# A change to a kernel

A Trainium2 kernel in raw Bass for eight cores. Each change is traced through the code before it is run; then its result is given, and at the end why.

## The inputs

From the reference program:

~~~python
kernel_name = 'mk_seq_preln_d1_jaxref_1024_f5beac'
def setup_inputs(seed: int = 0):
    np.random.seed(seed)
    _w = jnp.asarray
    def _L0_attn_setup():
        import jax, jax.numpy as jnp
        import numpy as np
        HEADS = 16
        key = jax.random.key(seed)
        k0, k1, k2, k3 = jax.random.split(key, 4)
        B, S, E, D = (4, 2048, 1024, 64)
        return {'x': jax.random.normal(k0, (B, S, E), dtype=jnp.float32), 'Wq': jax.random.normal(k1, (E, D), dtype=jnp.float32) * E ** (-0.5), 'Wk': jax.random.normal(k2, (E, D), dtype=jnp.float32) * E ** (-0.5), 'Wv': jax.random.normal(k3, (E, D), dtype=jnp.float32) * E ** (-0.5)}
    _L0_attn_in = _L0_attn_setup()
    def _L0_ffn_setup():
        import jax, jax.numpy as jnp
        import numpy as np
        DIM = 1024
        def _reference_tuple_inner(x, W_r, W_k, W_v, mu_r, mu_k):
            B, T, C = x.shape
            x_prev = jnp.concatenate([jnp.zeros((B, 1, C), x.dtype), x[:, :-1, :]], axis=1)
            xr = mu_r * x + (1.0 - mu_r) * x_prev
            xk = mu_k * x + (1.0 - mu_k) * x_prev
            r = jax.nn.sigmoid(jnp.einsum('btc,dc->btd', xr, W_r))
            k = jnp.einsum('btc,dc->btd', xk, W_k)
            k_act = jnp.square(jax.nn.relu(k))
            out = r * jnp.einsum('btc,dc->btd', k_act, W_v)
            new_state = x[:, -1, :]
            return (out, new_state)
        key = jax.random.key(seed)
        ks = jax.random.split(key, 6)
        B, T, C = (8, 2048, DIM)
        x = jax.random.normal(ks[0], (B, T, C), dtype=jnp.float32)
        s = 1.0 / np.sqrt(C)
        W_r = jax.random.uniform(ks[1], (C, C), jnp.float32, -s, s)
        W_k = jax.random.uniform(ks[2], (C, C), jnp.float32, -s, s)
        W_v = jax.random.uniform(ks[3], (C, C), jnp.float32, -s, s)
        mu_r = jax.random.uniform(ks[4], (C,), jnp.float32)
        mu_k = jax.random.uniform(ks[5], (C,), jnp.float32)
        return {'x': x, 'W_r': W_r, 'W_k': W_k, 'W_v': W_v, 'mu_r': mu_r, 'mu_k': mu_k}
    _L0_ffn_in = _L0_ffn_setup()
    _d = {
        "L0_attn_x": _L0_attn_in["x"],
        "L0_attn_Wq": _L0_attn_in["Wq"],
        "L0_attn_Wk": _L0_attn_in["Wk"],
        "L0_attn_Wv": _L0_attn_in["Wv"],
        "L0_ffn_W_r": _L0_ffn_in["W_r"],
        "L0_ffn_W_k": _L0_ffn_in["W_k"],
        "L0_ffn_W_v": _L0_ffn_in["W_v"],
        "L0_ffn_mu_r": _L0_ffn_in["mu_r"],
        "L0_ffn_mu_k": _L0_ffn_in["mu_k"],
    }
    _x0 = _d["L0_attn_x"]
    _d["L0_attn_x"] = jax.random.normal(jax.random.fold_in(jax.random.key(seed), 1), (4, 4096, 1024), dtype=_x0.dtype)
    del _x0
    return _d
~~~

## The kernel

This version passes the check below. Parts that the changes do not touch are left out, as marked.

~~~python
import numpy as np
from contextlib import ExitStack
import concourse.bass as bass
import concourse.mybir as mybir
from concourse.bass_utils import run_bass_kernel_spmd
F32 = mybir.dt.float32
BF16 = mybir.dt.bfloat16
AF = mybir.ActivationFunctionType
ALU = mybir.AluOpType
AX = mybir.AxisListType
S = 4096
C = 1024
D = 64
CT = 8
KT = 32
TT = 32
# ... lines 17 to 26 stand in the diff
LN2OUT = list(range(16))
_PROGRAM_CACHE = {}
def unit_order():
    groups = [[], [], [], [], [], [], [], []]
    for kt in range(4):
        for n in range(4):
            groups[n].append((kt, 512 * n, 512))
    for kt in range(4, 8):
        groups[1].append((kt, 0, 1024))
    for kt in range(8, 12):
        groups[2].append((kt, 0, 1024))
    for kt in range(4, 12):
        groups[3].append((kt, 1024, 1024))
    for kt in range(12, 16):
        for i0 in (0, 1024):
            groups[3].append((kt, i0, 1024))
    for kt in range(16, 20):
        for i0 in (0, 1024):
            groups[4].append((kt, i0, 1024))
    for kt in range(16):
        groups[5].append((kt, 2048, 1024))
    for kt in range(16):
        groups[7].append((kt, 3072, 1024))
    for kt in range(16, 20):
        for i0 in (2048, 3072):
            groups[7].append((kt, i0, 1024))
    for kt in range(20, 32):
        for i0 in (0, 1024, 2048, 3072):
            groups[7].append((kt, i0, 1024))
# ... lines 56 to 71 stand in the diff
    NU = len(units)
    g_first = {}
    pieces = {}
# ... lines 75 to 96 left out
    for u in range(NB, NU):
        ready = [k for k in range(KT) if k not in out_pos and last_unit[k] + 4 <= u]
# ... lines 99 to 102 left out
    for kt in range(KT):
        if kt not in out_pos:
            out_pos[kt] = len(out_pos)
    out_seq = sorted(out_pos, key=out_pos.get)
# ... lines 107 to 122 stand in the diff
        sp = e(nc.sbuf_tensor("sp", [128, TOWN], F32))
        nmean2 = e(nc.sbuf_tensor("nmean2", [128, TOWN], F32))
        vpe2 = e(nc.sbuf_tensor("vpe2", [128, TOWN], F32))
        rstd2 = e(nc.sbuf_tensor("rstd2", [128, TOWN], F32))
        nmr2 = e(nc.sbuf_tensor("nmr2", [128, TOWN], F32))
        negm = e(nc.sbuf_tensor("negm", [128, KT], F32))
        ellp = e(nc.sbuf_tensor("ellp", [128, KT * 8], F32))
        ell = e(nc.sbuf_tensor("ell", [128, KT], F32))
        rell = e(nc.sbuf_tensor("rell", [128, KT], F32))
        hx = e(nc.sbuf_tensor("hx", [128, 16], F32))
# ... lines 133 to 148 stand in the diff
        P0, = opens(p0_cm)
# ... lines 150 to 181 stand in the diff
                  nc.sbuf_tensor("tmp", [128, C], F32),
                  nc.sbuf_tensor("out_tok", [128, TOWN, D], F32),
                  nc.sbuf_tensor("rl", [128, 2, 1024], BF16)]
        dxk, rr, ka, tmp, out_tok, rl = [e(cm) for cm in r2b_cm]
        w8 = tmp[:, 0:512].rearrange("p (a d) -> p a d", d=D)
        od8 = tmp[:, 512:1024].rearrange("p (a d) -> p a d", d=D)
        F = [e(nc.psum_tensor(f"F{i}", [128, 1024], F32)) for i in range(2)]
# ... lines 189 to 194 stand in the diff
        closes(tb_cm)
# ... lines 196 to 209 stand in the diff
        D_WV2 = sem("D_WV2")
# ... lines 211 to 231 stand in the diff
        A_EXP = sem("A_EXP")
        V_VS = sem("V_VS")
        P_O = sem("P_O")
# ... lines 235 to 237 left out
        V_ST2 = sem("V_ST2")
# ... lines 239 to 257 left out
        P_H = sem("P_H")
        V_H = sem("V_H")
        G_H = sem("G_H")
# ... lines 261 to 269 stand in the diff
        LN2GRP = [(3, 8), (8, 16), (0, 3)]
        ln2_grp = lambda t_: 0 if 3 <= t_ < 8 else 1 if t_ >= 8 else 2
# ... lines 272 to 277 left out
        FSEQ = []
        for q in range(4):
            FSEQ += [(kind, q, i) for kind in "RKV" for i in range(4)]
        f_at = {p: i for i, p in enumerate(FSEQ)}
        f_unit = lambda *p: F[f_at[p] % 3]
# ... lines 283 to 318 stand in the diff
                             in_=x_in[t_ * 128:(t_ + 1) * 128, :]).then_inc(D_R[t_], 16)
            for s in range(NP2, 5):
                c0 = 16 + 128 * (LN2SEQ[s] % 8)
                sy.wait_ge(A_Z1, s + 1)
                sy.dma_start_transpose(out=z1T[:, :, c0:c0 + 128],
                                       in_=z1[:, s % 2, :]).then_inc(D_T2[s % 2], 16)
            for q in range(4):
                if q < 3:
                    for j in range(4):
# ... lines 328 to 334 left out
                        if q >= 1:
                            sy.wait_ge(V_XK, xk_n(q - 1))
# ... lines 337 to 340 left out
                for j in range(4):
                    t_ = 4 * FBLK[q] + j
                    for h, cs in enumerate(LASTCS if 4 * q + j == 15 else [slice(0, C)]):
                        sy.wait_ge(V_Y, 4 * q + j + 1 + h)
                        sy.dma_start(out=y_out[t_ * 128:(t_ + 1) * 128, cs],
                                     in_=x1[:, t_, cs]).then_inc(D_Y, 16)
# ... lines 347 to 392 stand in the diff
                g.wait_ge(D_R[t_], 16)
                n = 4 * t_
                g.tensor_tensor(fold[:, 0:512], x1[:, t_, 0:512], x1[:, t_, 512:1024],
                                ALU.add).then_inc(G_XF, 1)
                g.wait_ge(G_XF, n + 1)
                g.tensor_tensor(fold[:, 512:768], fold[:, 0:256], fold[:, 256:512],
                                ALU.add).then_inc(G_XF, 1)
                g.wait_ge(G_XF, n + 2)
                g.tensor_tensor(fold[:, 768:896], fold[:, 512:640], fold[:, 640:768],
                                ALU.add).then_inc(G_XF, 1)
# ... lines 403 to 411 left out
            for i in (1, 2):
                a, b = LN2GRP[i]
                g.wait_ge(V_ST2, 7 * i + 6)
# ... lines 415 to 421 left out
            g.wait_ge(V_H, 7)
            g.tensor_tensor(hs[:, 4:5], hs[:, 3:4], mhalf[:, 0:1], ALU.pow).then_inc(G_H, 1)
# ... lines 424 to 540 stand in the diff
                             axis=AX.X).then_inc(V_VS, 1)
                v.wait_ge(V_VS, 3 * kt + 1)
                v.reciprocal(rell[:, kt:kt + 1], ell[:, kt:kt + 1]).then_inc(V_VS, 1)
                v.wait_ge(V_VS, 3 * kt + 2)
                v.tensor_scalar(vs[:, kt * D:(kt + 1) * D], vkt(kt),
                                rell[:, kt:kt + 1], None, ALU.mult).then_inc(V_VS, 1)
# ... lines 547 to 554 left out
            def ln2_stats(i):
# ... lines 556 to 561 left out
                if i:
                    v.wait_ge(V_ST2, n)
                v.scalar_tensor_tensor(w, xf[:, a:b, :], 0.125, o,
                                       ALU.mult, ALU.add).then_inc(V_ST2, 1)
                v.wait_ge(V_ST2, n + 1)
                v.scalar_tensor_tensor(od, bass.AP(so, a, [[TOWN, 128], [1, b - a], [0, D]]),
                                       -1.0 / D, o, ALU.mult, ALU.add).then_inc(V_ST2, 1)
                v.wait_ge(V_ST2, n + 3)
                v.tensor_tensor(w, w, od, ALU.mult).then_inc(V_ST2, 1)
                v.wait_ge(V_ST2, n + 4)
                v.reduce_sum(sp[:, a:b], w, axis=AX.X).then_inc(V_ST2, 1)
# ... lines 573 to 580 stand in the diff
                    v.wait_ge(A_SD, 1)
                    v.reciprocal(rstd2[:, a:b], vpe2[:, a:b]).then_inc(R_ST2, 1)
                v.wait_ge(V_ST2, 7 * i + 7)
                v.wait_ge(R_ST2, i + 1)
                v.tensor_tensor(nmr2[:, a:b], nmean2[:, a:b], rstd2[:, a:b],
                                ALU.mult).then_inc(V_NM, 1)
            def mix_d(c0, w, o, q, n_d):
                v.tensor_tensor(dxk[:, q % 2, :, o:o + w], z1T[:, :, c0:c0 + w],
                                z1T[:, :, c0 - 1:c0 + w - 1], ALU.subtract).then_inc(V_D, 1)
                v.wait_ge(V_D, n_d)
            def mix_r(c0, w, o, q):
                for ct in range(CT):
                    ins = v.scalar_tensor_tensor(
# ... lines 594 to 597 left out
            def mix_k(q):
                c0 = c_blk(q)
                v.wait_ge(V_XR, xr_n(q, 3))
                for ct in range(CT):
                    ins = v.scalar_tensor_tensor(
# ... lines 603 to 661 left out
            for q in range(4):
# ... lines 663 to 717 left out
                    mix_half(q + 1, 1)
                for j in range(0 if q else 3, 4):
# ... lines 720 to 801 stand in the diff
                t.matmul(f[:, 0:512], qk2[0:64, kt * 128:(kt + 1) * 128],
                         qk1[0:64, i0:i0 + 512], start=True, stop=True,
                         skip_group_check=True, tile_position=(0, 0)).then_inc(P_S, 1)
                if w == 1024:
                    t.matmul(f[:, 512:1024], qk1[64:128, kt * 128:(kt + 1) * 128],
                             qk2[64:128, i0 + 512:i0 + 1024], start=True, stop=True,
                             skip_group_check=True, tile_position=(64, 0)).then_inc(P_S, 1)
            def out_mm(kt):
                t.wait_ge(V_VS, 3 * kt + 3)
                for i, t_ in enumerate(LN2OUT):
                    ins = t.matmul(acc[:, t_, :], own_p(kt)[:, t_ * 128:(t_ + 1) * 128],
                                   vs[:, kt * D:(kt + 1) * D],
                                   start=(kt == out_seq[0] and i % 8 == 0), stop=(kt == KT - 1),
                                   skip_group_check=True)
# ... lines 816 to 913 stand in the diff
                    out_mm(out_after[u_])
            for kt in out_seq[len(out_after):]:
                out_mm(kt)
            t.wait_ge(A_EXP, NU)
            for kt in range(KT):
                for h in range(2):
                    ins = t.matmul(F[0][64 * h:64 * h + 64, 0:1],
# ... lines 921 to 923 left out
                                   skip_group_check=True,
                                   tile_position=(0, 64 * h))
                    if kt == KT - 1:
                        ins.then_inc(P_H, 1)
            def T2(s, n, to):
                t.wait_ge(A_Z1, n)
                for ct in range(CT):
                    src = (z1k[:, ct * 128:(ct + 1) * 128] if s == 0
                           else z1[:, s % 2, ct * 128:(ct + 1) * 128])
                    ins = t.transpose(to[:, ct, :], src, ident)
                ins.then_inc(P_T2, 1)
            def f_free(*p):
                if f_at[p] >= 3:
                    kind, q, i = FSEQ[f_at[p] - 3]
# ... lines 938 to 943 left out
            def R(q, j):
# ... lines 945 to 951 left out
                for ct in range(CT):
                    if q == 0 and j == 0:
                        t.wait_ge(V_XR, ct + 1)
                    for hh in range(2):
                        ins = t.matmul(f[:, hh * 512:(hh + 1) * 512],
# ... lines 957 to 979 left out
            def V(q, j):
# ... lines 981 to 984 left out
                if 4 * q + j == 15:
                    for cs in LASTCS:
                        for dt in range(CT):
                            ins = t.matmul(last_f(cs), ka[:, dt, j * 128:(j + 1) * 128],
# ... lines 989 to 993 left out
                for i in range(16):
# ... lines 995 to 997 left out
                    ins = t.matmul(f[:, hh * 512:(hh + 1) * 512],
# ... lines 999 to 1001 left out
                                   skip_group_check=True)
                ins.then_inc(P_F, 1)
            def warm(n):
                for i in range(n):
                    t.matmul(F[1][:, 0:512], ident, qk2[:, 0:512], start=True, stop=True,
                             skip_group_check=True)
# ... lines 1008 to 1015 left out
            for q in range(4):
# ... lines 1017 to 1022 left out
                if q == 0:
                    t.wait_ge(V_C, 2)
                    t.wait_ge(V_H, 3)
                    t.matmul(tf[1][:, 0:16], onesf[:, :], hx[:, :], start=True, stop=True,
                             skip_group_check=True).then_inc(P_H, 1)
        @block.scalar
# ... lines 1029 to 1038 stand in the diff
                    sc.wait_ge(V_MX, g_first[u_] + 1)
                if i0 == 0 and kt >= 20:
                    sc.wait_ge(P_O, out_pos[kt - 4] + 1)
                if i0 < 2048:
                    dst = own_p(kt)[:, i0:i0 + w]
                elif i0 == 2048:
                    dst = junk[:, u_ % 3, :]
                else:
                    dst = junkL[:, u_ % 3, 31 - kt:31 - kt + 1024]
                sc.wait_ge(P_S, ps_after[u_])
# ... lines 1049 to 1065 stand in the diff
            sc.activation(out_tok[:, 3:8, :], acc[:, 3:8, :], AF.Copy).then_inc(A_TOK, 1)
            sc.wait_ge(P_O, KT + 1)
            sc.activation(out_tok[:, 8:16, :], acc[:, 8:16, :], AF.Copy).then_inc(A_TOK, 1)
            sc.activation(out_tok[:, 0:3, :], acc[:, 0:3, :], AF.Copy).then_inc(A_TOK, 1)
            def ln2_apply(s):
# ... lines 1071 to 1079 left out
                sc.activation(z1k[:, :] if s == 0 else z1[:, s % 2, :], x1[:, t_, :],
                              AF.Identity,
                              bias=nmr2[:, t_:t_ + 1],
                              scale=rstd2[:, t_:t_ + 1]).then_inc(A_Z1, 1)
# ... lines 1084 to 1137 left out
def kernel(L0_attn_x, L0_attn_Wq, L0_attn_Wk, L0_attn_Wv,
           L0_ffn_W_r, L0_ffn_W_k, L0_ffn_W_v, L0_ffn_mu_r, L0_ffn_mu_k):
    x = np.ascontiguousarray(np.asarray(L0_attn_x, dtype=np.float32))
    Wq = np.asarray(L0_attn_Wq, dtype=np.float32)
    Wk = np.asarray(L0_attn_Wk, dtype=np.float32)
    Wv = np.asarray(L0_attn_Wv, dtype=np.float32)
    Wr = np.asarray(L0_ffn_W_r, dtype=np.float32)
    Wkf = np.asarray(L0_ffn_W_k, dtype=np.float32)
    Wvf = np.asarray(L0_ffn_W_v, dtype=np.float32)
    mur = np.asarray(L0_ffn_mu_r, dtype=np.float32)
    muk = np.asarray(L0_ffn_mu_k, dtype=np.float32)
# ... lines 1149 to 1161 stand in the diff
    in_maps = []
    for c in range(8):
# ... lines 1164 to 1178 stand in the diff
    for c in range(8):
        b, h = c // 2, c % 2
        y[b, h * 2048:(h + 1) * 2048] = np.asarray(res.results[c]["y_out"])
    return y
~~~

## The check

Each version is built for the chip and then run in the instruction-level simulator with its race detector on. The run must end, and the outputs must be finite and agree with the reference within bounds. A version can fail by a data race, a semaphore race, a deadlock, NaN or inf, wrong values, a read of memory that it has not written, or a refusal by the build. The simulator fills memory that was never written with NaN and refuses most reads of bytes that still belong to an earlier tile. The race detector takes semaphore waits and drains, with what follows from them, as order. Queue order serves between TensorE's matmuls and transposes, except in the row-tile case below; on another engine it does not order a compute instruction's write after an earlier compute instruction's read, whatever the distance. It also counts as data races, when nothing orders them, two engines on one PSUM bank and 32-partition quadrant, reads included; two matmuls from different row tiles of one tiling mode into one bank and quadrant; and two Pool instructions in which different Q7 cores both read or both write the same 16 partitions, the cores being counted from each operand's start partition. A wait on an engine's compute instruction covers its earlier compute instructions. Most reads of SBUF or PSUM bytes last written under another tensor's name are refused, padding included.

## Change 1, to the kernel above

~~~diff
--- before.py
+++ after.py
@@ -17,10 +17,8 @@
 TOWN = 16
 EPS = 1e-5
 RC = 1.0 / C
-NPT = 16
-NA = 12
-NSC = 4
-NF2 = 20
+NX = [1, 1, 1, 1, 2, 2, 4, 4, 4, 4, 4, 4]
+NF2 = 48
 NB = 64
 FBLK = [1, 2, 3, 0]
 LN2SEQ = [3] + list(range(4, 16)) + [0, 1, 2]
@@ -56,16 +54,16 @@
     return groups
 def build_program():
     nc = bass.Bass("TRN2", target_bir_lowering=False)
-    x_in = nc.dram_tensor("x_in", [S, C], F32, kind="ExternalInput").ap()
-    wqk_in = nc.dram_tensor("wqk_in", [128, 8 * 128], F32, kind="ExternalInput").ap()
-    wv_in = nc.dram_tensor("wv_in", [128, 8 * D], F32, kind="ExternalInput").ap()
+    x_in = nc.dram_tensor("x_in", [2048, C], F32, kind="ExternalInput").ap()
+    xt_in = nc.dram_tensor("xt_in", [TT, 128, C], F32, kind="ExternalInput").ap()
+    wqkv_in = nc.dram_tensor("wqkv_in", [128, CT * 192], F32, kind="ExternalInput").ap()
     wr_in = nc.dram_tensor("wr_in", [128, 8 * C], F32, kind="ExternalInput").ap()
     wk_in = nc.dram_tensor("wk_in", [128, 8 * C], F32, kind="ExternalInput").ap()
     wv2_in = nc.dram_tensor("wv2_in", [128, 8 * C], F32, kind="ExternalInput").ap()
     mu_in = nc.dram_tensor("mu_in", [128, 16], F32, kind="ExternalInput").ap()
     xh_in = nc.dram_tensor("xh_in", [128, 8], F32, kind="ExternalInput").ap()
     hmask_in = nc.dram_tensor("hmask_in", [128, 1], F32, kind="ExternalInput").ap()
-    idsw_in = nc.dram_tensor("idsw_in", [128, 256], F32, kind="ExternalInput").ap()
+    id_in = nc.dram_tensor("id_in", [128, 128], F32, kind="ExternalInput").ap()
     y_out = nc.dram_tensor("y_out", [2048, C], F32, kind="ExternalOutput").ap()
     groups = unit_order()
     units = [u for g in groups for u in g]
@@ -107,16 +105,20 @@
     ctx = ExitStack()
     e = ctx.enter_context
     with ctx:
-        idsw = e(nc.sbuf_tensor("idsw", [128, 256], BF16))
+        identf = e(nc.sbuf_tensor("identf", [128, 128], F32))
+        identb = e(nc.sbuf_tensor("identb", [128, 128], BF16))
+        identc = e(nc.sbuf_tensor("identc", [128, 128], BF16))
+        onesb = e(nc.sbuf_tensor("onesb", [128, 128], BF16))
+        wmean = e(nc.sbuf_tensor("wmean", [128, 192], F32))
+        gj = e(nc.sbuf_tensor("gj", [128, 2, 128], BF16))
         mu = e(nc.sbuf_tensor("mu", [128, 16], F32))
         hmask = e(nc.sbuf_tensor("hmask", [128, 1], F32))
         xh = e(nc.sbuf_tensor("xh", [128, 8], F32))
         onesf = e(nc.sbuf_tensor("onesf", [128, 128], F32))
         mhalf = e(nc.sbuf_tensor("mhalf", [128, 2], F32))
         dumb = e(nc.sbuf_tensor("dumb", [128, 4], F32))
-        bnst = e(nc.sbuf_tensor("bnst", [128, 4, 12], F32))
-        ag = e(nc.sbuf_tensor("ag", [128, TT, 2], F32))
         nmean = e(nc.sbuf_tensor("nmean", [128, TT], F32))
+        ssq = e(nc.sbuf_tensor("ssq", [128, TT], F32))
         vpe = e(nc.sbuf_tensor("vpe", [128, TT], F32))
         rstd = e(nc.sbuf_tensor("rstd", [128, TT], F32))
         so = e(nc.sbuf_tensor("so", [128, TOWN], F32))
@@ -133,16 +135,18 @@
         hs = e(nc.sbuf_tensor("hs", [128, 8], F32))
         hz = e(nc.sbuf_tensor("hz", [128, 8], F32))
         junkL = e(nc.sbuf_tensor("junkL", [128, 3, 1024 + KT], BF16))
-        vs = e(nc.sbuf_tensor("vs", [128, KT * D], BF16))
         def opens(cms):
             return [cm.__enter__() for cm in cms]
         def closes(cms):
             for cm in reversed(cms):
                 cm.__exit__(None, None, None)
-        wqk_cm = [nc.sbuf_tensor("wqk", [128, 8, 128], BF16),
-                  nc.sbuf_tensor("wv", [128, 8, D], BF16)]
-        wqk, wv = opens(wqk_cm)
-        closes(wqk_cm)
+        wc_cm = [nc.sbuf_tensor("wqkvc", [128, CT, 194], BF16)]
+        wqkvc, = opens(wc_cm)
+        closes(wc_cm)
+        vs = e(nc.sbuf_tensor("vs", [128, KT * D], BF16))
+        w_cm = [nc.sbuf_tensor("wqkv", [128, CT, 192], BF16)]
+        wqkv, = opens(w_cm)
+        closes(w_cm)
         xf_cm = [nc.sbuf_tensor("xf", [128, TOWN, D], F32)]
         xf, = [e(cm) for cm in xf_cm]
         p0_cm = [nc.sbuf_tensor("P0", [128, 16, 2048], BF16)]
@@ -150,32 +154,29 @@
         closes(p0_cm)
         x1_cm = [nc.sbuf_tensor("x1", [128, TOWN, C], F32)]
         x1, = [e(cm) for cm in x1_cm]
-        r1a_cm = [nc.sbuf_tensor("xst", [128, 8, C], F32),
-                  nc.sbuf_tensor("zst", [128, 8, C], BF16),
-                  nc.sbuf_tensor("zT", [128, 2, 8, 1024], BF16)]
-        xst, zst, zT = opens(r1a_cm)
+        r1a_cm = [nc.sbuf_tensor("xT", [128, TT, CT, 128], BF16)]
+        xT, = opens(r1a_cm)
         closes(r1a_cm)
         r1b_cm = [nc.sbuf_tensor("wr", [128, 8, C], BF16),
                   nc.sbuf_tensor("wk", [128, 8, C], BF16),
                   nc.sbuf_tensor("wv2", [128, 8, C], BF16),
                   nc.sbuf_tensor("z1T", [128, 8, 1040], BF16)]
         wr, wk, wv2, z1T = [e(cm) for cm in r1b_cm]
-        fold_cm = [nc.sbuf_tensor("fold", [128, 896], F32)]
-        fold, = opens(fold_cm)
+        fold_cm = [nc.sbuf_tensor("fold", [128, 896], F32),
+                   nc.sbuf_tensor("qkv", [128, KT, 192], BF16)]
+        fold, qkv = opens(fold_cm)
         closes(fold_cm)
         r1c_cm = [nc.sbuf_tensor("xr", [128, 8, 512], BF16),
                   nc.sbuf_tensor("z1", [128, 2, C], BF16),
                   nc.sbuf_tensor("z1k", [128, C], BF16),
                   nc.sbuf_tensor("fill1", [128, 448], F32)]
         xr, z1, z1k, _f1 = [e(cm) for cm in r1c_cm]
-        r2a_cm = [nc.sbuf_tensor("qk1", [128, S], BF16),
-                  nc.sbuf_tensor("qk2", [128, S], BF16),
+        r2a_cm = [nc.sbuf_tensor("qk", [128, 2, S], BF16),
                   nc.sbuf_tensor("Prot", [128, 4, 2048], BF16),
-                  nc.sbuf_tensor("junk", [128, 3, 1024], BF16),
-                  nc.sbuf_tensor("vT", [128, 2, 512], BF16),
-                  nc.sbuf_tensor("v_sb", [128, 4, 2, 4, D], BF16)]
-        qk1, qk2, Prot, junk, vT, v_sb = opens(r2a_cm)
+                  nc.sbuf_tensor("junk", [128, 3, 1024], BF16)]
+        qk, Prot, junk = opens(r2a_cm)
         closes(r2a_cm)
+        qk1, qk2 = qk[:, 0, :], qk[:, 1, :]
         r2b_cm = [nc.sbuf_tensor("dxk", [128, 2, 8, 512], BF16),
                   nc.sbuf_tensor("rr", [128, 4, C], BF16),
                   nc.sbuf_tensor("ka", [128, 8, 512], BF16),
@@ -189,6 +190,12 @@
         tx_cm = [nc.psum_tensor(f"tx{i}", [128, 8, 128], BF16) for i in range(2)]
         tx = opens(tx_cm)
         closes(tx_cm)
+        pj_cm = [nc.psum_tensor(f"pj{i}", [128, 512], F32) for i in range(4)]
+        pj = opens(pj_cm)
+        closes(pj_cm)
+        mt_cm = [nc.psum_tensor(f"mt{i}", [128, 2, 512], BF16) for i in range(4)]
+        mt = opens(mt_cm)
+        closes(mt_cm)
         F.append(e(nc.psum_tensor("F2", [128, 1024], F32)))
         tb_cm = [nc.psum_tensor(f"tb{i}", [128, 8, 128], BF16) for i in range(2)]
         tb = opens(tb_cm)
@@ -196,14 +203,14 @@
         tf_cm = [nc.psum_tensor(f"tf{i}", [128, 512], F32) for i in range(2)]
         tf = opens(tf_cm)
         closes(tf_cm)
+        mxp = pj[3]
+        mxt = mt[3][:, :, 0:256]
         acc = e(nc.psum_tensor("acc", [128, TOWN, D], F32))
         sem = lambda name: e(nc.semaphore(name))
         D_ID = sem("D_ID")
-        D_WQK = sem("D_WQK")
-        D_WV = sem("D_WV")
+        D_W = sem("D_W")
         D_C = sem("D_C")
-        D_X = [sem(f"D_X{s}") for s in range(8)]
-        D_ZT = [sem(f"D_ZT{s}") for s in range(8)]
+        D_XT = [sem(f"D_XT{s}") for s in range(len(NX))]
         D_R = [sem(f"D_R{t}") for t in range(TOWN)]
         D_WR = sem("D_WR")
         D_WK = sem("D_WK")
@@ -211,21 +218,14 @@
         D_T2 = [sem(f"D_T2{i}") for i in range(2)]
         D_Y = sem("D_Y")
         V_C = sem("V_C")
+        P_CS = sem("P_CS")
+        V_W = sem("V_W")
+        P_PR = sem("P_PR")
         V_ST = sem("V_ST")
-        V_SC = sem("V_SC")
         G_ST = sem("G_ST")
-        G_Z = sem("G_Z")
+        V_E = sem("V_E")
         P_T = sem("P_T")
-        A_T = sem("A_T")
         V_T = sem("V_T")
-        P_QK = sem("P_QK")
-        V_QK = sem("V_QK")
-        P_SW = sem("P_SW")
-        V_SW = sem("V_SW")
-        P_V = sem("P_V")
-        V_V = sem("V_V")
-        P_VT = sem("P_VT")
-        V_VT = sem("V_VT")
         P_MX = sem("P_MX")
         V_MX = sem("V_MX")
         P_S = sem("P_S")
@@ -261,9 +261,10 @@
         block = e(nc.Block())
         def own_p(kt):
             return P0[:, kt, :] if kt < 16 else Prot[:, kt % 4, :]
-        zt_n = lambda i: 16 * ((i - NPT) // 8 + 1)
+        xt_of = [n for n, w in enumerate(NX) for _ in range(w)]
+        xt_at = [sum(NX[:n]) for n in range(len(NX))]
         def vkt(kt):
-            return v_sb[:, kt // 8, (kt // 4) % 2, kt % 4, :]
+            return qkv[:, kt, 128:192]
         c_blk = lambda q: 16 + 512 * (FBLK[q] % 2)
         xr_n = lambda q, j: 8 + j if q == 0 else 2 * q + 10 + j // 2
         xk_n = lambda q: 8 + q
@@ -283,36 +284,10 @@
         t2_n = lambda s: 16 * ((s - NP2) // 2 + 1)
         @block.sync
         def _(sy):
-            def load_x(i):
-                if i >= 8:
-                    sy.wait_ge(G_Z, i - 7)
-                sy.dma_start(out=xst[:, i % 8, :],
-                             in_=x_in[i * 128:(i + 1) * 128, :]).then_inc(D_X[i % 8], 16)
-            def turn_z(i):
-                sc = i // 8
-                sy.wait_ge(G_Z, i + 1)
-                if i % 8 == 0:
-                    sy.wait_ge(P_QK, 2 * (sc - 2) + 2)
-                    sy.wait_ge(P_V, 2 * (sc - 2) + 2)
-                sy.dma_start_transpose(
-                    out=zT[:, sc % 2, :, (i % 8) * 128:(i % 8 + 1) * 128],
-                    in_=zst[:, i % 8, :]).then_inc(D_ZT[i % 8], 16)
-            for i in range(24):
-                load_x(i)
-            for i in range(16, 20, 2):
-                turn_z(i)
-                turn_z(i + 1)
-                load_x(i + 8)
-                load_x(i + 9)
-            for i in range(20, 24):
-                turn_z(i)
-            for i in range(28, TT):
-                load_x(i)
+            sy.dma_start(out=identf[:, :], in_=id_in).then_inc(D_ID, 16)
             sy.dma_start(out=mu[:, :], in_=mu_in).then_inc(D_C, 16)
             sy.dma_start(out=hmask[:, :], in_=hmask_in).then_inc(D_C, 16)
             sy.dma_start(out=xh[:, :], in_=xh_in).then_inc(D_C, 16)
-            for i in range(24, TT):
-                turn_z(i)
             for t_ in range(TOWN):
                 sy.wait_ge(P_O, out_pos[t_] + 1)
                 sy.dma_start(out=x1[:, t_, :],
@@ -347,46 +322,18 @@
             sy.wait_ge(D_Y, 16 * (TOWN + 2))
         @block.gpsimd
         def _(g):
-            g.dma_start(out=idsw[:, :], in_=idsw_in).then_inc(D_ID, 16)
-            g.wait_ge(D_X[1], 16)
-            g.dma_start(out=wqk[:, :, :].rearrange("p a b -> p (a b)"),
-                        in_=wqk_in).then_inc(D_WQK, 16)
-            g.wait_ge(V_C, 2)
-            def scale(h):
-                sl = slice(2 * h, 2 * h + 2)
-                if h < NSC:
-                    n = h
-                    g.wait_ge(V_SC, 2 * h + 2)
-                else:
-                    n = NSC + 3 * (h - NSC) + 2
-                    g.wait_ge(V_ST, 6 * h + 6)
-                    g.tensor_scalar(nmean[:, sl], ag[:, sl, 0], -1.0, None,
-                                    ALU.mult).then_inc(G_ST, 1)
-                    g.tensor_scalar(vpe[:, sl], ag[:, sl, 1], EPS, None,
-                                    ALU.add).then_inc(G_ST, 1)
-                    g.wait_ge(G_ST, n)
-                g.tensor_tensor(rstd[:, sl], vpe[:, sl],
-                                bass.AP(mhalf, 0, [[2, 128], [0, 2]]),
+            g.dma_start(out=wqkv[:, :, :].rearrange("p a b -> p (a b)"),
+                        in_=wqkv_in).then_inc(D_W, 16)
+            for n, w in enumerate(NX):
+                i = xt_at[n]
+                g.dma_start(out=xT[:, i:i + w, :, :].rearrange("p n a b -> p n (a b)"),
+                            in_=xt_in[i:i + w].rearrange("n p c -> p n c")).then_inc(D_XT[n], 16)
+            g.wait_ge(V_C, 1)
+            for i in range(TT):
+                g.wait_ge(V_ST, 3 * i + 3)
+                g.tensor_tensor(rstd[:, i:i + 1], vpe[:, i:i + 1], mhalf[:, 0:1],
                                 ALU.pow).then_inc(G_ST, 1)
-                g.wait_ge(G_ST, n + 1)
-            def apply(i):
-                if NPT <= i - 8:
-                    g.wait_ge(D_ZT[i % 8], zt_n(i - 8))
-                elif i >= 8:
-                    g.wait_ge(P_T, i - 7)
-                g.tensor_scalar(zst[:, i % 8, :], xst[:, i % 8, :],
-                                nmean[:, i:i + 1], rstd[:, i:i + 1],
-                                ALU.add, ALU.mult).then_inc(G_Z, 1)
-            for h in range(TT // 2):
-                scale(h)
-                apply(2 * h)
-                apply(2 * h + 1)
-                if h == 1:
-                    g.dma_start(out=wv[:, :, :].rearrange("p a b -> p (a b)"),
-                                in_=wv_in).then_inc(D_WV, 16)
-            g.wait_ge(G_Z, TT)
-            for i in range(TT - 8, TT):
-                g.wait_ge(D_ZT[i % 8], zt_n(i))
+            g.wait_ge(P_PR, TT)
             g.dma_start(out=wr[:, :, :].rearrange("p a b -> p (a b)"),
                         in_=wr_in).then_inc(D_WR, 16)
             for t_ in range(TOWN):
@@ -424,117 +371,59 @@
         @block.vector
         def _(v):
             v.memset(mhalf[:, :], -0.5).then_inc(V_C, 1)
+            v.memset(onesb[:, :], 1.0).then_inc(V_C, 1)
+            v.memset(dumb[:, :], 0.0).then_inc(V_C, 1)
             v.memset(onesf[:, :], 1.0).then_inc(V_C, 1)
-            v.memset(dumb[:, :], 0.0).then_inc(V_C, 1)
-            def stats_a(i):
-                v.wait_ge(D_X[i % 8], 16 * (i // 8 + 1))
-                v.bn_stats(bnst[:, i % 4, 0:6], xst[:, i % 8, 0:512]).then_inc(V_ST, 1)
-            def stats_b(i):
-                v.bn_stats(bnst[:, i % 4, 6:12], xst[:, i % 8, 512:1024]).then_inc(V_ST, 1)
+            v.memset(wqkvc[:, :, 192:194], 1.0).then_inc(V_W, 1)
+            v.wait_ge(D_ID, 16)
+            v.tensor_copy(identb[:, :], identf[:, :]).then_inc(V_C, 1)
+            v.tensor_scalar(identc[:, :], identf[:, :], RC, None, ALU.mult).then_inc(V_C, 1)
+            v.wait_ge(P_CS, 1)
+            v.tensor_scalar(wmean[:, :], mxp[:, 0:192], RC, None, ALU.mult).then_inc(V_W, 1)
+            v.wait_ge(V_W, 2)
+            for h in range(2):
+                v.tensor_tensor(wqkvc[:, 4 * h:4 * h + 4, 0:192], wqkv[:, 4 * h:4 * h + 4, :],
+                                bass.AP(wmean, 0, [[192, 128], [0, 4], [1, 192]]),
+                                ALU.subtract).then_inc(V_W, 1)
+            def stats(i):
+                b = pj[i % 3]
+                v.wait_ge(P_PR, i + 1)
+                v.tensor_scalar(nmean[:, i:i + 1], b[:, 192:193], -RC, None,
+                                ALU.mult).then_inc(V_ST, 1)
+                v.scalar_tensor_tensor(gj[:, i % 2, :], b[:, 256:384], EPS * C, identc[:, :],
+                                       ALU.add, ALU.mult,
+                                       accum_out=ssq[:, i:i + 1]).then_inc(V_ST, 1)
                 v.wait_ge(V_ST, 3 * i + 2)
-                v.bn_aggr(ag[:, i, :], bnst[:, i % 4, :]).then_inc(V_ST, 1)
-            def stats(i):
-                stats_a(i)
-                stats_b(i)
-            def t_evac(i):
-                v.wait_ge(P_T, i + 1)
-                v.tensor_copy(zT[:, i // 8, :, (i % 8) * 128:(i % 8 + 1) * 128],
-                              tx[i % 2][:, :, :]).then_inc(V_T, 1)
-            def qk_evac(n):
-                v.wait_ge(P_QK, n + 1)
-                v.tensor_copy(qk1[:, n * 512:(n + 1) * 512], tf[0][:, :]).then_inc(V_QK, 1)
-            def sw_evac(n):
-                v.wait_ge(P_SW, n + 1)
-                v.tensor_copy(qk2[:, n * 512:(n + 1) * 512], tf[1][:, :]).then_inc(V_SW, 1)
-            def v_evac(sc):
-                v.wait_ge(P_V, 2 * sc + 2)
-                v.tensor_copy(vT[:, sc % 2, :], tf[1][:, :]).then_inc(V_V, 1)
-            def vt_evac(sc):
-                v.wait_ge(P_VT, sc + 1)
-                v.tensor_copy(v_sb[:, sc, :, :, :],
-                              tb[1][:, 0:4, :].rearrange("p m (h d) -> p h m d", d=D)
-                              ).then_inc(V_VT, 1)
+                v.scalar_tensor_tensor(vpe[:, i:i + 1], nmean[:, i:i + 1], nmean[:, i:i + 1],
+                                       ssq[:, i:i + 1], ALU.mult, ALU.subtract,
+                                       reverse1=True).then_inc(V_ST, 1)
+            def qkv_evac(i):
+                v.wait_ge(G_ST, i + 1)
+                v.tensor_scalar(qkv[:, i, :], pj[i % 3][:, 0:192], rstd[:, i:i + 1], None,
+                                ALU.mult).then_inc(V_E, 1)
+            def t_evac(p):
+                v.wait_ge(P_T, p + 1)
+                v.tensor_copy(qk[:, :, 256 * p:256 * p + 256],
+                              mxt[:, :, :]).then_inc(V_T, 1)
             def mx(n):
                 v.wait_ge(P_MX, n + 1)
                 v.reduce_max(negm[:, 4 * n:4 * n + 4],
-                             tf[0][:, :].rearrange("p (a b) -> p a b", b=128),
+                             mxp[:, :].rearrange("p (a b) -> p a b", b=128),
                              axis=AX.X, negate=True).then_inc(V_MX, 1)
-            for h in range(NSC):
-                stats(2 * h)
-                stats(2 * h + 1)
-                sl = slice(2 * h, 2 * h + 2)
-                v.wait_ge(V_ST, 6 * h + 6)
-                v.tensor_scalar(nmean[:, sl], ag[:, sl, 0], -1.0, None,
-                                ALU.mult).then_inc(V_SC, 1)
-                v.tensor_scalar(vpe[:, sl], ag[:, sl, 1], EPS, None,
-                                ALU.add).then_inc(V_SC, 1)
-            stats(8)
-            qk_evac(0)
-            stats_a(9)
-            sw_evac(0)
-            stats_b(9)
-            mx(0)
-            stats(10)
-            stats(11)
-            stats(12)
-            stats_a(13)
-            qk_evac(1)
-            stats_b(13)
-            sw_evac(1)
-            stats_a(14)
-            mx(1)
-            stats_b(14)
-            stats(15)
-            qk_evac(2)
-            stats_a(16)
-            sw_evac(2)
-            mx(2)
-            t_evac(12)
-            t_evac(13)
-            stats_b(16)
-            v_evac(0)
-            stats_a(17)
+            for i in range(TT):
+                stats(i)
+                if i >= 1:
+                    qkv_evac(i - 1)
+                if i >= 3 and i % 2 == 1:
+                    t_evac((i - 3) // 2)
+                if i == 5:
+                    mx(0)
+                elif i >= 10 and i % 4 == 2:
+                    mx((i - 6) // 4)
+            qkv_evac(TT - 1)
             t_evac(14)
             t_evac(15)
-            stats_b(17)
-            vt_evac(0)
-            stats(18)
-            qk_evac(3)
-            stats_a(19)
-            sw_evac(3)
-            mx(3)
-            stats_b(19)
-            stats(20)
-            stats(21)
-            v_evac(1)
-            stats(22)
-            vt_evac(1)
-            stats(23)
-            stats(24)
-            stats(25)
-            qk_evac(4)
-            sw_evac(4)
-            mx(4)
-            stats(26)
-            stats(27)
-            qk_evac(5)
-            stats_a(28)
-            sw_evac(5)
-            mx(5)
-            stats_b(28)
-            stats(29)
-            v_evac(2)
-            stats(30)
-            vt_evac(2)
-            stats(31)
-            qk_evac(6)
-            sw_evac(6)
-            mx(6)
-            qk_evac(7)
-            sw_evac(7)
             mx(7)
-            v_evac(3)
-            vt_evac(3)
             for kt in range(KT):
                 v.wait_ge(A_EXP, last_unit[kt] + 1)
                 v.reduce_sum(ell[:, kt:kt + 1], ellp[:, 8 * kt:8 * kt + pieces[kt]],
@@ -573,8 +462,8 @@
                 v.wait_ge(V_ST2, n + 5)
                 v.scalar_tensor_tensor(vpe2[:, a:b], sp[:, a:b], 1.0 / D, vpe[:, a:b],
                                        ALU.mult, ALU.add).then_inc(V_ST2, 1)
-                v.scalar_tensor_tensor(nmean2[:, a:b], so[:, a:b], -1.0 / D, ag[:, a:b, 0],
-                                       ALU.mult, ALU.subtract).then_inc(V_ST2, 1)
+                v.scalar_tensor_tensor(nmean2[:, a:b], so[:, a:b], -1.0 / D, nmean[:, a:b],
+                                       ALU.mult, ALU.add).then_inc(V_ST2, 1)
             def ln2_shift(i):
                 a, b = LN2GRP[i]
                 if i == 0:
@@ -720,82 +609,58 @@
                     result(q, j)
         @block.tensor
         def _(t):
-            ident = idsw[:, 0:128]
-            swap = idsw[:, 128:256]
-            def T(i):
-                t.wait_ge(G_Z, i + 1)
-                if i - 2 >= NA:
-                    t.wait_ge(V_T, i - 1 - NA)
-                elif i >= 2:
-                    t.wait_ge(A_T, i - 1)
-                for ct in range(CT):
-                    ins = t.transpose(tx[i % 2][:, ct, :],
-                                      zst[:, i % 8, ct * 128:(ct + 1) * 128], ident)
+            ident = identb[:, :]
+            def gram(i, a=0, b=CT, first=True):
+                for ct in range(a, b):
+                    t.matmul(pj[i % 3][:, 256:384], xT[:, i, ct, :], xT[:, i, ct, :],
+                             start=(first and ct == 0), stop=(ct == CT - 1),
+                             skip_group_check=True)
+            def proj(i, a=0, b=CT):
+                for ct in range(a, b):
+                    if i == 0 and ct % 4 == 0:
+                        t.wait_ge(V_W, 3 + ct // 4)
+                    ins = t.matmul(pj[i % 3][:, 0:193], xT[:, i, ct, :], wqkvc[:, ct, 0:193],
+                                   start=False, stop=(ct == CT - 1), skip_group_check=True)
+                if b == CT:
+                    ins.then_inc(P_PR, 1)
+            def PR(i, h):
+                if h == 0:
+                    t.wait_ge(D_XT[xt_of[i]], 16)
+                    if i >= 3:
+                        t.wait_ge(V_E, i - 2)
+                gram(i, 4 * h, 4 * h + 4)
+                proj(i, 4 * h, 4 * h + 4)
+            def T(p):
+                t.wait_ge(V_E, 2 * p + 2)
+                if p >= 1:
+                    t.wait_ge(V_T, p)
+                if p >= 2 and p % 2 == 0:
+                    t.wait_ge(V_MX, p // 2)
+                for j in range(2):
+                    i = 2 * p + j
+                    o = slice(128 * j, 128 * j + 128)
+                    t.transpose(mxt[:, 0, o], qkv[:, i, 0:128], ident)
+                    t.transpose(mxt[0:64, 1, o], qkv[:, i, 64:128], ident,
+                                tile_position=(0, 0))
+                    ins = t.transpose(mxt[64:128, 1, o], qkv[:, i, 0:64], ident,
+                                      tile_position=(0, 64))
                 ins.then_inc(P_T, 1)
-            def QK(n, a=0, b=CT):
-                if n == 0:
-                    t.wait_ge(D_WQK, 16)
-                if n < 3:
-                    t.wait_ge(A_T, 4 * n + 4)
-                elif n < 4:
-                    t.wait_ge(V_T, 4 * n + 4 - NA)
-                else:
-                    for i in range(4 * n, 4 * n + 4):
-                        t.wait_ge(D_ZT[i % 8], zt_n(i))
-                if n >= 1:
-                    t.wait_ge(V_MX, n)
-                for ct in range(a, b):
-                    ins = t.matmul(tf[0][:, :], wqk[:, ct, :],
-                                   zT[:, (n // 2) % 2, ct, (n % 2) * 512:(n % 2 + 1) * 512],
-                                   start=(ct == 0), stop=(ct == CT - 1),
-                                   skip_group_check=True)
-                if b == CT:
-                    ins.then_inc(P_QK, 1)
-            def SW(n):
-                t.wait_ge(V_QK, n + 1)
-                if n in (1, 2, 5, 7):
-                    t.wait_ge(V_SW, n)
-                elif n:
-                    t.wait_ge(V_VT, 1 if n == 3 else n // 2)
-                t.matmul(tf[1][:, :], swap, qk1[:, n * 512:(n + 1) * 512],
-                         start=True, stop=True, skip_group_check=True).then_inc(P_SW, 1)
             def MX(n):
-                h = slice(64, 128) if n else slice(0, 64)
-                kk, qq = (qk1, qk2) if n else (qk2, qk1)
-                t.wait_ge(V_QK, n + 1)
-                if n == 0:
-                    t.wait_ge(V_SW, 1)
+                h = slice(64, 128)
+                t.wait_ge(V_T, 2 * n + 2)
                 for a in range(4):
                     kt = 4 * n + a
-                    ins = t.matmul(tf[0][:, a * 128:(a + 1) * 128],
-                                   kk[h, kt * 128:(kt + 1) * 128], qq[h, 0:512:4],
+                    ins = t.matmul(mxp[:, a * 128:(a + 1) * 128],
+                                   qk1[h, kt * 128:(kt + 1) * 128], qk2[h, 0:512:4],
                                    start=True, stop=True, skip_group_check=True,
-                                   tile_position=(64 if n else 0, 0))
+                                   tile_position=(64, 0))
                 ins.then_inc(P_MX, 1)
-            def VP(sc, a=0, b=CT):
-                if sc == 0:
-                    t.wait_ge(D_WV, 16)
-                t.wait_ge(V_SW, 2 * sc + 2 if sc else 3)
-                for ct in range(a, b):
-                    for h in range(2):
-                        ins = t.matmul(tf[1][64 * h:64 * h + 64, :], wv[:, ct, :],
-                                       zT[:, sc % 2, ct, h * 512:(h + 1) * 512],
-                                       start=(ct == 0), stop=(ct == CT - 1),
-                                       skip_group_check=True, tile_position=(0, 64 * h))
-                        if ct == CT - 1:
-                            ins.then_inc(P_V, 1)
-            def VT(sc):
-                t.wait_ge(V_V, sc + 1)
-                for m in range(4):
-                    ins = t.transpose(tb[1][:, m, :],
-                                      vT[:, sc % 2, m * 128:(m + 1) * 128], ident)
-                ins.then_inc(P_VT, 1)
             def fill(u_):
                 kt, i0, w = units[u_]
                 if u_ in g_first:
-                    t.wait_ge(V_SW, g_first[u_] + 1)
+                    t.wait_ge(V_T, 2 * g_first[u_] + 2)
                 if u_ == NF2:
-                    t.wait_ge(V_T, NPT - NA)
+                    t.wait_ge(V_E, TT)
                 if f_prev[u_] >= 0:
                     t.wait_ge(A_EXP, f_prev[u_] + 1)
                 f = F[f_of[u_]]
@@ -816,98 +681,51 @@
                     if i == 15 or kt == KT - 1 and i == 7:
                         ins.then_inc(P_O, 1)
             begun = 0
+            ready = 0
+            n_units = [sum(len(g) for g in groups[:n + 1]) for n in range(len(groups))]
             def scores(n):
                 nonlocal begun
                 for _ in range(n):
                     fill(begun)
                     begun += 1
-            def QK2(n):
-                QK(n, 0, 4)
-                scores(1)
-                QK(n, 4, CT)
-            def VP2(sc):
-                VP(sc, 0, 4)
-                scores(1)
-                VP(sc, 4, CT)
-            t.wait_ge(D_ID, 16)
-            T(0)
-            T(1)
-            T(2)
-            T(3)
-            QK(0)
-            T(4)
-            T(5)
-            SW(0)
-            T(6)
-            MX(0)
-            scores(1)
-            T(7)
-            scores(1)
-            QK(1, 0, 4)
-            T(8)
-            scores(1)
-            QK(1, 4, CT)
-            T(9)
-            scores(1)
-            SW(1)
-            MX(1)
-            T(10)
-            T(11)
-            scores(2)
-            QK2(2)
-            scores(1)
-            T(12)
-            scores(1)
-            SW(2)
-            MX(2)
-            T(13)
-            scores(1)
-            VP2(0)
-            scores(1)
+            t.wait_ge(V_C, 2)
+            for _ in range(40):
+                t.matmul(F[0][:, 0:128], onesb[:, :], onesb[:, :], start=True, stop=True,
+                         skip_group_check=True)
+            t.wait_ge(D_W, 16)
+            for ct in range(CT):
+                ins = t.matmul(mxp[:, 0:192], onesb[:, :], wqkv[:, ct, :], start=(ct == 0),
+                               stop=(ct == CT - 1), skip_group_check=True)
+            ins.then_inc(P_CS, 1)
+            t.wait_ge(D_XT[0], 16)
+            gram(0)
+            t.wait_ge(D_XT[1], 16)
+            gram(1)
+            proj(0)
+            proj(1)
+            t.wait_ge(V_C, 5)
+            for i in range(2, TT):
+                for h in range(2):
+                    PR(i, h)
+                    if i >= 6 and begun < ready:
+                        scores(1)
+                if i % 2 == 1:
+                    T((i - 3) // 2)
+                if i == 5:
+                    MX(0)
+                    ready = n_units[0]
+                elif i >= 10 and i % 4 == 2:
+                    MX((i - 6) // 4)
+                    ready = n_units[(i - 6) // 4]
             T(14)
             scores(1)
             T(15)
-            VT(0)
-            scores(3)
-            QK2(3)
-            scores(2)
-            SW(3)
             scores(1)
-            MX(3)
-            VP2(1)
-            scores(4)
-            VT(1)
-            scores(6)
-            QK2(4)
-            scores(2)
-            SW(4)
-            MX(4)
-            scores(7)
-            QK2(5)
-            scores(2)
-            SW(5)
-            MX(5)
-            scores(1)
-            VP2(2)
-            scores(1)
-            VT(2)
-            scores(6)
-            QK2(6)
-            scores(2)
-            SW(6)
-            MX(6)
-            scores(2)
-            QK2(7)
-            scores(2)
-            SW(7)
             MX(7)
-            scores(1)
-            VP2(3)
-            scores(1)
-            VT(3)
-            assert begun == NB
+            scores(NF2 - begun)
+            scores(NB - begun)
             t.wait_ge(V_MX, 8)
-            t.wait_ge(V_VT, 4)
+            t.wait_ge(V_E, TT)
             for u_ in range(NB, NU):
                 fill(u_)
                 if u_ in out_after:
@@ -1029,10 +847,6 @@
         def _(sc):
             sc.wait_ge(V_C, 3)
             sc.activation(dumb[:, 1:2], dumb[:, 0:1], AF.Exp)
-            def t_evac(i):
-                sc.wait_ge(P_T, i + 1)
-                sc.activation(zT[:, i // 8, :, (i % 8) * 128:(i % 8 + 1) * 128],
-                              tx[i % 2][:, :, :], AF.Copy).then_inc(A_T, 1)
             def exps(u_):
                 kt, i0, w = units[u_]
                 if u_ in g_first:
@@ -1049,17 +863,7 @@
                 sc.activation(dst, F[f_of[u_]][:, 0:w], AF.Exp, bias=negm[:, kt:kt + 1],
                               accum_out=ellp[:, ell_col[u_]:ell_col[u_] + 1]
                               ).then_inc(A_EXP, 1)
-            for i in range(8):
-                t_evac(i)
-            exps(0)
-            exps(1)
-            t_evac(8)
-            exps(2)
-            t_evac(9)
-            exps(3)
-            for i in range(10, NA):
-                t_evac(i)
-            for u_ in range(4, NU):
+            for u_ in range(NU):
                 exps(u_)
             sc.activation(dumb[:, 2:3], dumb[:, 0:1], AF.Sqrt)
             sc.wait_ge(P_O, KT)
@@ -1149,13 +953,11 @@
     def rows(w):
         n = w.shape[1]
         return np.ascontiguousarray(w.reshape(8, 128, n).transpose(1, 0, 2).reshape(128, 8 * n))
-    wqk = rows(np.concatenate([Wq, Wk], axis=1))
-    wv = rows(Wv)
+    wqkv = rows(np.concatenate([Wq, Wk, Wv], axis=1))
     wr, wk, wv2 = rows(Wr.T), rows(Wkf.T), rows(Wvf.T)
     mu_sb = np.ascontiguousarray(
         np.concatenate([mur.reshape(8, 128).T, muk.reshape(8, 128).T], axis=1))
     ident = np.eye(128, dtype=np.float32)
-    idsw = np.ascontiguousarray(np.concatenate([ident, np.roll(ident, 64, axis=1)], axis=1))
     if "nc" not in _PROGRAM_CACHE:
         _PROGRAM_CACHE["nc"] = build_program()
     nc = _PROGRAM_CACHE["nc"]
@@ -1164,15 +966,17 @@
         b, h = c // 2, c % 2
         own = x[b, h * 2048:(h + 1) * 2048]
         other = x[b, (1 - h) * 2048:(2 - h) * 2048]
-        xp = np.ascontiguousarray(np.concatenate([own, other], axis=0))
+        xp = np.concatenate([own, other], axis=0)
+        xt = np.ascontiguousarray(
+            xp.reshape(TT, 128, CT, 128).transpose(0, 3, 2, 1)).reshape(TT, 128, C)
         in_maps.append({
-            "x_in": xp,
-            "wqk_in": wqk, "wv_in": wv,
+            "x_in": np.ascontiguousarray(own), "xt_in": xt,
+            "wqkv_in": wqkv,
             "wr_in": wr, "wk_in": wk, "wv2_in": wv2,
             "mu_in": mu_sb,
             "xh_in": np.ascontiguousarray(xp[S - 1].reshape(8, 128).T),
             "hmask_in": np.full((128, 1), float(h), dtype=np.float32),
-            "idsw_in": idsw,
+            "id_in": ident,
         })
     res = run_bass_kernel_spmd(nc, in_maps, core_ids=list(range(8)))
     y = np.empty((4, S, C), dtype=np.float32)
~~~

### Trace

1. The diff, hunk by hunk.
   - Constants: NX batches (sum 32), NF2 20 to 48.
   - Inputs: x_in halves to the own rows; transposed xt_in; merged wqkv_in; id_in.
   - SBUF: identf/identb/identc, onesb, wmean, gj, ssq; wqkvc under vs, wqkv under xf, xT under wr..z1T, qkv beside fold; qk merges qk1 and qk2.
   - PSUM: pj0-3 and mt0-3, with mxp = pj[3] and mxt in mt[3].
   - Semaphores: D_W, D_XT, P_CS, V_W, P_PR, V_E added; the old chain removed.
   - Sync: x loads and DMA transposes removed.
   - Pool: loads, pow per tile, wr load behind P_PR.
   - Vector: weight centring, stats, qkv_evac, t_evac, mx; ln2 uses nmean.
   - TensorE: gram, proj, T, MX, new order.
   - ScalarE: t_evac removed, exps(0..NU-1) straight.
   - Host: new layouts.

2. PSUM banks. F0 and F1 take 4 KiB each, banks 0-3. Each pj tile is 512 fp32, one bank, so pj0-3 are banks 4-7. Each mt tile is 2x512 bf16 = 2 KiB, so mt[3] is also bank 7. F2 then takes 4-5 and acc 6-7. Thus mxp and mxt share bank 7, and pj0/pj1 lie under F2. Does F2 start too early? `if u_ == NF2: t.wait_ge(V_E, TT)` makes every pj evacuation precede it. acc is first used after `t.wait_ge(V_MX, 8)` and V_E of 32. Those two joins close at those lines.

3. Accumulation in pj. gram starts the bank at ct 0 into columns 256:384; proj uses `start=False` on columns 0:193. The Trainium skill's PSUM page says a starting matmul clears the whole bank's bits on the quadrants written, so proj's first write overwrites and later ones add. For i=0,1 each full gram precedes its proj; for i>=2 gram's ct 0 precedes proj's. pj[i % 3] is reused after `V_E >= i-2`, e.g. i=3 waits for qkv_evac(0). Closed.

4. Weight centring. V_W counts memset 1, wmean 2, halves 3 and 4; proj(0) waits 3 then 4. wmean reads mxp after P_CS 1, and T(0) writes bank 7 only after V_E 2, which is later on Vector. The `v.wait_ge(V_W, 2)` also covers identc, an earlier instruction of that engine. Closed.

5. Statistics. Column 192 is the row sum, nmean = -sum/1024. ssq = sum over the diagonal of (G + 1024 eps)/1024 = mean square + eps. vpe is ssq minus nmean squared, gated by `V_ST >= 3i+2`. One PSUM tensor input per instruction, bf16 outputs in SBUF. The sign flip in nmean2 (ADD instead of SUBTRACT) matches nmean = -mean. Values agree.

6. SBUF reuse. xT is 32*8*128*2 = 65536 bytes, inside wr, wk, wv2 and z1T (3*16384 + 16640); the wr load waits `P_PR >= 32`. The gates of wk and wv2 are left out. qkv (12288 bytes) follows fold (3584) and underlies xr, z1 and z1k; vs has consumed v by then through the out_mm chain. V_C: onesf moved to count 4, and TensorE has waited for 5. Nothing fails here.

7. Early trips of the T/MX chain. T(p) is issued at i = 2p+3, waits `V_E >= 2p+2`, `V_T >= p`, and for even p >= 2 `V_MX >= p/2`. i=3: T(0), P_T 1; Vector's t_evac(0) waits P_T 1, V_T 1. i=5: T(1) waits V_T 1; MX(0) waits V_T 2; mx(0) gives V_MX 1. i=7: T(2) waits V_T 2 and V_MX 1. i=10: MX(1) waits V_T 4, after T(3) at i=9. No cycle: t_evac(1) needs stats(5), whose projection is issued earlier on TensorE. The middle holds.

8. Last trips. On TensorE, i=29 gives `T((i - 3) // 2)` = T(13); i=31 gives (31-3)//2 = 14, so T(14) is issued inside the loop. After the loop the code again reads `T(14)`, `scores(1)`, `T(15)`. Vector mirrors this: at i=31 `t_evac((i - 3) // 2)` is t_evac(14), followed by `qkv_evac(TT - 1)`, `t_evac(14)`, `t_evac(15)`. Is the doubled pair harmless because it is doubled on both sides?

9. Counts. Before i=31 P_T is 14. The first T(14) raises it to 15. The second T(14) waits V_E 30, V_T 14 and V_MX 7, exactly the waits the first already met; it does not wait for V_T 15. It therefore follows directly, writing mxt in bank 7, all 128 partitions. Vector's first t_evac(14) waits `P_T >= 15`, met by the first T(14), and reads the same bytes of bank 7. Nothing orders the second T(14)'s writes against that read: TensorE is not held for V_T 15, and Vector is not held for P_T 16.

10. The slip also runs on. The second t_evac(14) waits only for P_T 15. t_evac(15) waits for P_T 16, which the second T(14) gives, so T(15), ending at 17, is not awaited. T(15) waits V_T 15, given by the first t_evac(14), so it may write under the second one. MX(7) waits V_T 16, given by the second t_evac(14), and may write bank 7 under t_evac(15). Each is an unordered TensorE write against a Vector read in one bank and quadrant. qk columns 3840:4096 may also receive tile 14's data.

11. Could anything stop the run earlier? No wait is unreachable: P_T ends at 17 and V_T at 17, above every target. The new engine operands check as legal.

12. Weighing: the doubled T(14) leaves bank 7 written by TensorE while Vector may read it, on the dependency structure of every schedule. The possible stale last pair of tiles ranks behind that. The forecast is a data race over mxt at the end of the projection phase.

Verdict before the run: it fails with a data race (chance of passing: 4 in 100).

### Result

The version failed with a data race.

~~~text
PsumBankConflict: PSUM bank conflict (core 0): DVE READ(mt3) and the earlier PE WRITE(mt3) both use PSUM bank 7, partitions 0-31, and nothing orders them: the earlier instruction is PE instruction #758 and engine DVE is only synchronized with PE instructions through #754.
Prior Instruction I-2165 :  PE Matmult out=[dt.bfloat16@mt3_set+128:[[1024, 128], [1, 128]]] in=[dt.bfloat16@identb_set:[[128, 128], [1, 128]], dt.bfloat16@qkv_set+5568:[[6144, 128], [1, 128]]] start_tensor_calc=True stop_tensor_calc=True is_transpose=True tile_size=(128, 128) tile_position=(0, 0) 
Current Instruction I-658 : DVE TensorCopy out=[dt.bfloat16@qk_set+3584:[[8192, 128], [4096, 2], [1, 256]]] in=[dt.bfloat16@mt3_set:[[1024, 128], [512, 2], [1, 256]]]  update:S[V_T]++1
~~~

## Trying a fix

Steps 8 and 9 found this fault. PE #758 is the second `T(14)`'s transpose of tile 29 (`qkv_set+5568` = 29*192) into mt3. The DVE read is a `t_evac(14)` (`qk_set+3584` = 256*14), ordered only through #754, the first `T(14)`'s end. Each side's repeated call must go.

~~~diff
--- before.py
+++ after.py
@@ -422,5 +422,4 @@
                     mx((i - 6) // 4)
             qkv_evac(TT - 1)
-            t_evac(14)
             t_evac(15)
             mx(7)
@@ -718,5 +717,4 @@
                     MX((i - 6) // 4)
                     ready = n_units[(i - 6) // 4]
-            T(14)
             scores(1)
             T(15)
~~~

With one call per pair, P_T and V_T both end at 16: `t_evac(15)` waits for `T(15)`, which waits for the only `t_evac(14)`, and MX(7) waits for both. The kept `scores(1)` calls bring begun from 46 to 48, equal to NF2, so no count turns negative. The remaining risk is a later fault that the race hid, in the SBUF overlays, in left-out lines or in the new statistics; the printed gates look sound, so a pass is likely. Chance of passing: 80 in 100.

The patched version passed the check.

The pass confirms that one `T(14)` and one `t_evac(14)` suffice, and that the race hid no further fault which this check sees; the patched version was not run on a chip. The patch cures the fault: it removes the unguarded rewrite of bank 7 and adds no wait. It gives up neither an overlap nor a part of the change. The two hunks were run together, so no run shows what either does alone.

## Why change 1 failed

The deciding rule is the check's, and it agrees with the Trainium skill's PSUM page: two engines on one PSUM bank and quadrant need an order between them. A wait for a count gives that order only if the counted increment comes from the call that the wait means, from a later one on the same engine, or from a call issued behind a wait for one of these. Here the targets are computed from the index, so they hold only if each index is called once.

Before the change, each index of T and of its evacuation was called once: T and Vector's `t_evac` by hand, ScalarE's `t_evac` partly in short loops. From i = 2 on, `T(i)` also waited for the evacuation of tile i - 2, on A_T or V_T, before it rewrote `tx[i % 2]`.

A chip is at risk too: the same page reports an error and mostly wrong read data when such accesses coincide. Whether they coincide in time was not run on a chip.

The trace in hindsight. Steps 8 and 9 decided it, by evaluating (31-3)//2 = 14 and finding that the second T(14) needs only counts already met.

The run-on of step 10 is gone from the patched version as well, since P_T 16 there comes from T(15) and V_T 16 from t_evac(15).

Step 10's "tile 14's data" is misnamed: it is the data of pair 14, tiles 28 and 29. Step 6 leaves the wk and wv2 gates and the out_mm chain partly on left-out lines; the patched version's pass settles those for the simulator only.

To carry over. When a loop is software-pipelined and its drain is written by hand, compute the index the last trip issues and check that the tail starts one past it, on each engine. A call repeated on both sides of a counting semaphore still shifts by one every wait on it whose target is computed from a later index.
